# A change to a kernel

A Trainium2 kernel in raw Bass. Each change is traced through the code before it is run; then its result is given, and at the end why.

## The inputs

From the reference program:

~~~python
kernel_name = 'mk_conv_preact_d4_conv_nhwc128_r2_9071e2'
~~~

The reference program's inputs, by name, type and shape:

~~~text
x: float32 [16, 48, 48, 64]
L0_conv_Wf: float32 [64, 132]
L0_conv_bf: float32 [132]
L0_conv_k0: float32 [3, 3, 1, 64]
L0_conv_k1: float32 [5, 5, 1, 64]
L0_conv_k2: float32 [7, 7, 1, 64]
L0_conv_Wh: float32 [64, 64]
L0_conv_bh: float32 [64]
L0_conv_gamma: float32 [64]
L0_conv_beta: float32 [64]
L0_conv_Wp: float32 [64, 64]
L0_conv_bp: float32 [64]
L1_conv_ln_w: float32 [64]
L1_conv_ln_b: float32 [64]
L1_conv_w1: float32 [512, 64]
L1_conv_w2: float32 [64, 256]
L2_conv_A_kernel: float32 [64, 7, 7]
L2_conv_B_kernel: float32 [64, 7, 7]
L2_conv_gate_A_kernel: float32 [64, 7, 7]
L2_conv_gate_B_kernel: float32 [64, 7, 7]
L2_conv_W_out: float32 [64, 64]
L2_conv_b_out: float32 [64]
L3_conv_kernel: float32 [3, 3, 64, 64]
L3_conv_bias: float32 [64]
L3_conv_offset_w: float32 [3, 3, 64, 18]
L3_conv_offset_b: float32 [18]
~~~

## The kernel

This version passes the check below. Parts that the changes do not touch are left out, as marked.

~~~python
import concourse.bass as bass
from concourse import mybir
from collections import namedtuple
from contextlib import ExitStack
FP32 = mybir.dt.float32
BF16 = mybir.dt.bfloat16
I32 = mybir.dt.int32
U32 = mybir.dt.uint32
ALU = mybir.AluOpType
ACT = mybir.ActivationFunctionType
AX = mybir.AxisListType
B, H, W, C = 16, 48, 48, 64
# ... lines 13 to 15 left out
NR = H // 2
# ... lines 17 to 38 left out
NI = 4
# ... lines 40 to 70 left out
class Tensors:
    def __init__(self, nc, ctx, ins, out):
        def sb(name, shape, dt=FP32):
            return ctx.enter_context(nc.sbuf_tensor(name, shape, dt))
# ... lines 75 to 112 left out
def phase_prep(nc, T):
    I = T.ins
    with ExitStack() as ctx:
        def sb(name, shape, dt=FP32):
            return ctx.enter_context(nc.sbuf_tensor(name, shape, dt))
        S = sems(nc, ctx, "p_load p_taps p_const p_dve p_pe p_zero p_pad p_toep p_iota")
# ... lines 119 to 335 left out
class GroupNorm:
    USES = 4 * NI
    def __init__(self, nc, ctx, T):
        def sb(name, shape):
            return ctx.enter_context(nc.sbuf_tensor("gn_" + name, shape, FP32))
# ... lines 341 to 348 left out
        self.S = sems(nc, ctx, "gn_squared gn_reduced gn_summed gn_var gn_std")
    def use(self, G, stage, m):
        return G * self.USES + stage * NI + m
# ... lines 352 to 384 left out
    def rows(self, ap, np_, tiles):
        return bc(ap[0:np_, :], [np_, tiles, C], 1)
# ... lines 387 to 400 left out
        last = nc.tensor.matmul(ps, lhs_of(off), rhs_of(off), start=(k == 0), stop=(off == reach))
    return last
class Stages:
    COUNT = 6
    def __init__(self, nc, ctx):
        self.sem = sems(nc, ctx, "stage").stage
# ... lines 407 to 410 left out
class StageA:
    STEPS = [12, 4, 4] + [12, 8, 7] * (NI - 1) + [8, 6, 6] + [1, 1, 1]
# ... lines 413 to 416 left out
        self.S = sems(nc, ctx, "a_x_in0 a_x_in1 a_used a_xn a_xt_full a_xt_free a_q_full a_c_full a_q_free a_c_free a_q_out0 a_q_out1")
# ... lines 418 to 429 left out
    def sp(self, sp, G, k):
        nc, T, S = self.nc, self.T, self.S
        k, p = divmod(k, 3)
        if p:
            return
        x_in, q_out = (S.a_x_in0, S.a_x_in1), (S.a_q_out0, S.a_q_out1)
        def load(m):
            pair_dma(nc, sp, self.xs[:, m % 2, :, :], self.xd, G * NI + m, x_in[m % 2], True)
        def store(m):
            sp.wait_ge(S.a_q_free, 16 * G + 4 * m + 4)
            pair_dma(nc, sp, self.qs[:, m % 2, :, :], self.qd, G * NI + m, q_out[m % 2], False)
        if k == 0:
            self.st.enter(sp, G, 0)
            for u in range(2):
                sp.dma_start(self.xs[W:PITCH, u, :, :].rearrange("p r c -> p (r c)"), T.zgap[:, 0:NR * C]).then_inc(x_in[u], 16)
            load(0)
            load(1)
        if 1 <= k <= 2:
            sp.wait_ge(S.a_used, NI * G + k)
            load(k + 1)
        if k >= 2:
            store(k - 2)
        if k == 5:
# ... lines 453 to 459 stand in the diff
        m = k - 1
        if k == 0 and p == 0:
            self.st.enter(act, G, 0)
# ... lines 463 to 468 stand in the diff
                ps = self.pst[g % 2]
                nc.scalar.activation(self.xt[:, 4 * g:4 * g + 4, :], ps, ACT.Copy)
                for h in (0, PITCH):
# ... lines 472 to 479 stand in the diff
            for g in (0, 1) if p == 1 else (2, 3):
                act.wait_ge(S.a_q_full, 16 * G + 4 * m + g + 1)
# ... lines 482 to 487 stand in the diff
    def pe(self, pe, G, k):
        nc, T, S, gn = self.nc, self.T, self.S, self.gn
        k, p = divmod(k, 3)
        m = k - 1
        if k == 0 and p == 0:
            self.st.enter(pe, G, 0)
        if 1 <= k <= NI and p == 0:
            pe.wait_ge(S.a_xn, NI * G + m + 1)
            for g in range(6):
                upto(pe, S.a_xt_free, 24 * G + 6 * m + g - 1)
                for i in range(4):
                    last = nc.tensor.transpose(self.pst[g % 2][:, i, :], self.xn[:, m % 2, 4 * g + i, :], T.ident[0:PP, 0:PP])
                last.then_inc(S.a_xt_full, 1)
        if k < NI and p == 0:
            gn.pe_sum(pe, self.psn, PP, gn.use(G, 0, k))
        if 1 <= k <= NI and p:
            for g in (0, 1) if p == 1 else (2, 3):
                pe.wait_ge(S.a_xt_free, 24 * G + 6 * m + -(-(6 * g + 6) // 4))
                upto(pe, S.a_q_free, 16 * G + 4 * m + g)
                for i in range(6):
                    last = nc.tensor.matmul(self.psq[:, i, :], self.xt[:, 6 * g + i, :], T.wf[:, 0:C + 4], start=True, stop=True)
                last.then_inc(S.a_q_full, 1)
                if g < 3:
                    pe.wait_ge(S.a_xt_free, 24 * G + 6 * m + 2 * g + 2)
                    upto(pe, S.a_c_free, 12 * G + 3 * m + g)
                    for i in range(8):
                        last = nc.tensor.matmul(self.psc[:, i, :], self.xm[:, 8 * g + i, :], T.wf[:, C + 4:2 * C + 4], start=True, stop=True)
                    last.then_inc(S.a_c_full, 1)
        if k == NI and p == 2:
            pe.wait_ge(S.a_q_full, 16 * (G + 1))
            self.st.leave(pe)
    def dve(self, dve, link, G, k):
        nc, T, S, gn, v = self.nc, self.T, self.S, self.gn, self.nc.vector
        x_in = (S.a_x_in0, S.a_x_in1)
        k, p = divmod(k, 3)
        m = k - 1
        i = gn.use(G, 0, min(k, NI - 1))
        if k == 0 and p == 0:
            self.st.enter(dve, G, 0)
            v.memset(self.xn[:, :, :, C:C + 1], 1.0)
            v.memset(self.xm[:, :, W:PITCH], 0.0)
            v.memset(T.R[:, 0:C, :, 0:R0], 0.0)
            v.memset(T.R[:, 0:C, :, R0 + NR:R0 + NR + 2], 0.0)
        if k < NI and p == 0:
            dve.wait_ge(x_in[k % 2], 80 * G + 16 + 32 * (k // 2 + 1))
            gn.dve_sums(dve, PP, self.xs[:, k % 2, :, :], self.sq[:, :, :], i)
            gn.dve_var(dve, link, self.psn, PP, i)
        if 1 <= k <= NI and p:
            for g in (0, 1) if p == 1 else (2,):
                dve.wait_ge(S.a_c_full, 12 * G + 3 * m + g + 1)
                dst = T.R[:, 0:C, m, R0 + 8 * g:R0 + 8 * g + 8].rearrange("p c r -> p r c")
                v.tensor_copy(dst, self.psc).then_inc(S.a_c_free, 1)
        if k < NI and p == 2:
            gn.dve_scale(dve, link, PP, i)
            xu = self.xn[:, k % 2, :, 0:C]
            v.tensor_tensor(xu, self.xs[:, k % 2, :, :], gn.rows(gn.a, PP, NR), ALU.mult).then_inc(S.a_used, 1)
            dve.wait_ge(S.a_used, NI * G + k + 1)
            v.tensor_tensor(xu, xu, gn.rows(gn.d, PP, NR), ALU.add).then_inc(S.a_xn, 1)
        if k == NI and p == 2:
            dve.wait_ge(S.a_c_free, 12 * (G + 1))
            self.st.leave(dve)
class StageB:
    STEPS = [8] * 19
# ... lines 551 to 554 left out
        self.S = sems(nc, ctx, "b_t00 b_t01 b_t10 b_t11 b_t20 b_t21 b_gap b_halo b_c0 b_c1 b_c2 b_g0 b_g1 b_g2 b_mir b_acc b_mean b_ctx b_gt")
        S = self.S
# ... lines 557 to 567 left out
    def sp(self, sp, G, k):
        nc, T, S = self.nc, self.T, self.S
        def load(l, q):
            for hi in range(2):
                src = bass.AP(T.zl0.tensor, T.zl0.offset + ORG + PITCH * (1 - hi) - (W - 1) + BASE0[l] * PITCH + 4 * q * ZL0,
                              [[1, W], [ZL0, 4], [1, LB[l]]])
                dst = halves(self.tt[:, q % 2, OB[l]:OB[l] + 4 * LB[l]])[hi].rearrange("p (c t) -> p c t", c=4)
                sp.dma_start(dst, src).then_inc(self.t_in[l][q % 2], 16)
        if k == 0:
            self.st.enter(sp, G, 1)
            n = 2 * (OB[2] + 4 * LB[2])
            sp.dma_start(self.tt[W:PITCH, :, :].rearrange("p k t -> p (k t)"), T.zgap[:, 0:n]).then_inc(S.b_gap, 16)
            for q in range(2):
                for l in range(3):
                    load(l, q)
        for l in range(3):
            q = k + 1 - l
            if 2 <= q < 16:
                sp.wait_ge(self.full[l], 16 * G + q - 1)
                load(l, q)
        if k == 18:
            self.st.leave(sp)
    def pe(self, pe, G, k):
        nc, T, S = self.nc, self.T, self.S
        mid = slice(R0, R0 + NR)
# ... lines 593 to 610 left out
                    if l == 0:
                        return T.R[:, 4 * q + c, :, R0 + off:R0 + off + NR]
                    src = self.b1[:, q % 4, :, :] if l == 1 else self.b2[:, q % 3, :, :]
                    return src[:, NI * c:NI * c + NI, R0 + off:R0 + off + NR]
                last = conv_mms(nc, self.ps[l][:, NI * c:NI * c + NI, :], lhs, rhs, RD0[l])
            last.then_inc(self.full[l], 1)
        q = k - 2
        if 0 <= q < 16:
            upto(pe, S.b_acc, 16 * G + q - 1)
            nc.tensor.matmul(self.psm[q % 2], T.mirror[:, :], self.b2[:, q % 3, :, mid], start=True, stop=True).then_inc(S.b_mir, 1)
        if k == 18:
            pe.wait_ge(S.b_mean, 16 * (G + 1))
            for b in range(NI):
                last = nc.tensor.matmul(self.psg[:, b:b + 1], self.csum[:, :, b], T.onesp[:, 0:1], start=True, stop=True)
# ... lines 625 to 631 stand in the diff
            self.st.enter(act, G, 1)
        for l in range(3):
            q = k - l
            if not 0 <= q < 16:
                continue
            act.wait_ge(self.full[l], 16 * G + q + 1)
            if l == 0:
                upto(act, S.b_acc, 16 * G + q - 3)
                dst = self.b1[:, q % 4, :, mid]
            elif l == 1:
                upto(act, S.b_mir, 16 * G + q - 2)
                dst = self.b2[:, q % 3, :, mid]
            else:
# ... lines 645 to 650 stand in the diff
            act.wait_ge(S.b_gt, G + 1)
            self.st.leave(act)
    def dve(self, dve, link, G, k):
        nc, T, S, v = self.nc, self.T, self.S, self.nc.vector
        mid = slice(R0, R0 + NR)
        if k == 0:
            self.st.enter(dve, G, 1)
            for t in (self.b1, self.b2):
                v.memset(t[:, :, :, 0:R0], 0.0)
                last = v.memset(t[:, :, :, R0 + NR:NR + 4], 0.0)
            last.then_inc(S.b_halo, 1)
        q = k - 3
        if 0 <= q < 16:
            rc = T.R[:, 4 * q:4 * q + 4, :, mid]
            four = [PP, 4, NI, NR]
            def quad(t):
                return t.rearrange("p (c b) r -> p c b r", c=4)
            gate = [bc(T.R[:, C + 1 + l, :, mid], four, 1) for l in range(3)]
            x1, x3, pm = quad(self.b1[:, q % 4, :, mid]), quad(self.b3[:, q % 2, :, :]), quad(self.psm[q % 2])
            dve.wait_ge(S.b_g2, 16 * G + q + 1)
            v.tensor_reduce(self.csum[:, 4 * q:4 * q + 4, :].rearrange("p c b -> p (c b)"), self.b3[:, q % 2, :, :], AX.X, ALU.add).then_inc(S.b_mean, 1)
            link(v.tensor_tensor(rc, x1, gate[0], ALU.mult))
            dve.wait_ge(S.b_mir, 16 * G + q + 1)
            link(v.tensor_tensor(self.tmp[:, :, :, :], pm, gate[1], ALU.mult))
            link(v.tensor_tensor(rc, rc, self.tmp[:, :, :, :], ALU.add))
            link(v.tensor_tensor(self.tmp[:, :, :, :], x3, gate[2], ALU.mult))
            v.tensor_tensor(rc, rc, self.tmp[:, :, :, :], ALU.add).then_inc(S.b_acc, 1)
            dve.wait_ge(S.b_acc, 16 * G + q + 1)
        if k == 18:
            link(v.memset(T.R[:, C + 1, :, mid], 1.0))
            self.st.leave(dve)
class StageC:
    STEPS = [2, 8, 8, 4] + [8, 9, 12, 4] * (NI - 1) + [8, 1, 7, 1] + [1] * 4
# ... lines 684 to 687 left out
        self.S = sems(nc, ctx, "c_x_in0 c_x_in1 c_q_in0 c_q_in1 c_t_full c_t_free c_gw c_gwr c_m_full c_m_free c_xo c_sq c_var c_std c_aug c_x1 c_out0 c_out1")
# ... lines 689 to 708 left out
    def sp(self, sp, G, k):
        nc, T, S = self.nc, self.T, self.S
        k, p = divmod(k, 4)
        if p:
            return
        x_in, q_in, out = (S.c_x_in0, S.c_x_in1), (S.c_q_in0, S.c_q_in1), (S.c_out0, S.c_out1)
        def load_q(m):
            pair_dma(nc, sp, self.qs[:, m % 2, :, :], self.qd, G * NI + m, q_in[m % 2], True)
        def load_x(m):
            pair_dma(nc, sp, self.xs[:, m % 2, :, :], self.xd, G * NI + m, x_in[m % 2], True)
        if k == 0:
            self.st.enter(sp, G, 2)
            for u in range(2):
                for t, sem in ((self.qs, q_in), (self.xs, x_in)):
                    sp.dma_start(t[W:PITCH, u, :, :].rearrange("p r c -> p (r c)"), T.zgap[:, 0:NR * C]).then_inc(sem[u], 16)
            for u in range(2):
                load_q(u)
                load_x(u)
        if 1 <= k <= 2:
            sp.wait_ge(S.c_xo, NI * G + k)
            load_q(k + 1)
        if k >= 2:
            m = k - 2
            sp.wait_ge(S.c_x1, NI * G + m + 1)
            pair_dma(nc, sp, self.xs[:, m % 2, :, :], self.od, G * NI + m, out[m % 2], False)
            if m < 2:
                sp.wait_ge(out[m % 2], 64 * G + 32)
                load_x(m + 2)
        if k == 5:
            for u in range(2):
                sp.wait_ge(out[u], 64 * (G + 1))
            self.st.leave(sp)
    def pe(self, pe, G, k):
        nc, T, S = self.nc, self.T, self.S
# ... lines 743 to 764 left out
            for g in range(3):
                pe.wait_ge(S.c_t_free, 48 * G + t2 + 2 * g + 2)
                upto(pe, S.c_m_free, 24 * G + m2 + g - 1)
                for i in range(8):
                    last = nc.tensor.matmul(self.psm[(m2 + g) % 2][:, i, :], self.xt[:, 8 * g + i, :], T.wp[:, :], start=True, stop=True)
                last.then_inc(S.c_m_full, 1)
        if k < NI and p == 2:
            pe.wait_ge(S.c_gwr, NI * G + k + 1)
            for g in range(3):
                pe.wait_ge(S.c_t_free, 48 * G + t1 + 2 * g + 2)
                upto(pe, S.c_m_free, 24 * G + m1 + g - 1)
                for i in range(8):
                    last = nc.tensor.matmul(self.psm[(m1 + g) % 2][:, i, :], self.ct[:, 8 * g + i, :], T.wh[:, k % 2, :], start=True, stop=True)
                last.then_inc(S.c_m_full, 1)
# ... lines 779 to 798 stand in the diff
        if k < NI and p == 2:
            act.wait_ge(S.c_xo, NI * G + k + 1)
            nc.scalar.activation(self.sq[:, :, :], self.xo[:, u, :, 0:C], ACT.Square).then_inc(S.c_sq, 1)
        if k < NI and p == 3:
            act.wait_ge(S.c_var, NI * G + k + 1)
            nc.scalar.activation(self.rs[:, u, :], self.s2[:, u, :], ACT.Sqrt).then_inc(S.c_std, 1)
        if k == NI and p == 2:
            act.wait_ge(S.c_t_free, 48 * (G + 1))
            self.st.leave(act)
    def dve(self, dve, link, G, k):
        nc, T, S, v = self.nc, self.T, self.S, self.nc.vector
        x_in, q_in = (S.c_x_in0, S.c_x_in1), (S.c_q_in0, S.c_q_in1)
        k, p = divmod(k, 4)
        if k == 0 and p == 0:
# ... lines 813 to 847 left out
class StageL:
    HEAD = 3
    PER = 7
    STEPS = [17, 10, 14] + [14, 10, 10, 10, 10, 8, 12] * (NI - 1) + [14, 8, 6, 10, 10, 6, 8] + [1]
# ... lines 852 to 857 left out
        self.S = sems(nc, ctx, "l_in0 l_in1 l_xn l_sqh l_var l_std l_rstd l_ln l_hq l_tr_free l_tr_full l_ab_full l_relu l_fs l_gs l_g "
                               "l_gq l_o_full l_o_free l_x2 l_out0 l_out1")
# ... lines 860 to 878 left out
    def sp(self, sp, G, k):
        nc, T, S = self.nc, self.T, self.S
        lin, out = (S.l_in0, S.l_in1), (S.l_out0, S.l_out1)
        def load(m):
            with nc.allow_non_contiguous_dma(reason="256-byte rows"):
                sp.dma_start(self.xs[:, m % 2, :, :], self.sd[bass.ds(G * NI + m, 1), :, :, :].rearrange("a p j c -> (a p) j c")).then_inc(lin[m % 2], 16)
        if k == 0:
            self.st.enter(sp, G, 3)
            load(0)
            load(1)
        m, p = divmod(k - self.HEAD, self.PER)
        if k >= self.HEAD + self.PER and p == 0:
            m -= 1
            sp.wait_ge(S.l_x2, NI * G + m + 1)
            with nc.allow_non_contiguous_dma(reason="256-byte rows"):
                sp.dma_start(self.od[bass.ds(G * NI + m, 1), :, :, :].rearrange("a p j c -> (a p) j c"), self.xs[:, m % 2, :, :]).then_inc(out[m % 2], 16)
            if m + 2 < NI:
                sp.wait_ge(out[m % 2], 32 * G + 16)
                load(m + 2)
        if k == len(self.STEPS) - 1:
            for u in range(2):
                sp.wait_ge(out[u], 32 * (G + 1))
            self.st.leave(sp)
    def pe(self, pe, G, k):
        nc, T, S, gn = self.nc, self.T, self.S, self.gn
# ... lines 904 to 934 left out
        ahead = m < NI - 1
# ... lines 936 to 943 left out
        if p == 1 and ahead:
            gn.pe_sum(pe, self.psn, 128, gn.use(G, 1, m + 1))
        if p == 4:
            pe.wait_ge(S.l_gq, 2 * NI * G + 2 * m + 1)
            for q in range(3):
                g_transposes(m, q)
            products(m, 0)
        if p == 5:
            pe.wait_ge(S.l_gq, 2 * NI * G + 2 * m + 2)
            for q in range(3, 6):
                g_transposes(m, q)
        if p == 6:
            if ahead:
                h_transposes(m + 1)
            products(m, 1)
            products(m, 2)
# ... lines 960 to 966 stand in the diff
        def square(m):
            act.wait_ge(lin[m % 2], 32 * G + 16 * (m // 2 + 1))
            gn.act_square(act, self.xs[:, m % 2, :, :], self.sq[:, :, :], gn.use(G, 1, m))
        def square_h(m):
            act.wait_ge(S.l_xn, NI * G + m + 1)
            nc.scalar.activation(self.ex[:, :, :], self.xn[:, :, :], ACT.Square).then_inc(S.l_sqh, 1)
        def std_h(m):
            act.wait_ge(S.l_var, NI * G + m + 1)
            nc.scalar.activation(self.rs[:, :], self.s2[:, :], ACT.Sqrt).then_inc(S.l_std, 1)
        def layer_norm(m):
            act.wait_ge(S.l_rstd, NI * G + m + 1)
            for j in range(J):
                last = nc.scalar.activation(self.xn[:, j, :], self.xn[:, j, :], ACT.Identity, scale=self.rs[:, j:j + 1], bias=self.bs[:, j:j + 1])
            last.then_inc(S.l_ln, 1)
        def h_out(m):
            for q in range(J // 6):
                i = m * NT + q
                act.wait_ge(S.l_tr_full, NI * NT * G + i + 1)
                nc.scalar.activation(self.ht[:, 6 * q:6 * q + 6, :], self.ptr[i % 2], ACT.Copy).then_inc(S.l_tr_free, 1)
        def g_out(m, q):
            i = m * NT + J // 6 + q
            act.wait_ge(S.l_tr_full, NI * NT * G + i + 1)
            dst = self.gt[:, 3 * q:3 * q + 3, :, :].rearrange("p j a t -> p (j a) t")
            nc.scalar.activation(dst, self.ptr[i % 2], ACT.Copy).then_inc(S.l_tr_free, 1)
        def g_scaled(m, half):
            if half == 0:
                act.wait_ge(S.l_fs, NI * G + m + 1)
            for j in range(J // 2 * half, J // 2 * (half + 1)):
                last = nc.scalar.activation(self.g[:, j, :], self.g[:, j, :], ACT.Copy, scale=self.fs[:, j:j + 1])
            last.then_inc(S.l_gs, 1)
# ... lines 997 to 1028 stand in the diff
            layer_norm(m + 1)
# ... lines 1030 to 1040 stand in the diff
    def dve(self, dve, link, G, k):
        nc, T, S, gn, v = self.nc, self.T, self.S, self.gn, self.nc.vector
        lin = (S.l_in0, S.l_in1)
        shape = [128, J, C]
        xn = self.xn[:, :, :]
        def quantise(val, e, out, done):
            link(v.tensor_scalar(e.bitcast(I32), val.bitcast(I32), 0x7F800000, None, ALU.bitwise_and))
            link(v.tensor_scalar(e, e, 2.0 ** -6, 1.5 * 2.0 ** 20, ALU.max, ALU.mult))
            link(v.tensor_tensor(val, val, e, ALU.add))
            last = v.tensor_tensor(out, val, e, ALU.subtract)
            last.then_inc(done, 1) if done is not None else link(last)
        def sums(m):
            dve.wait_ge(lin[m % 2], 32 * G + 16 * (m // 2 + 1))
            gn.dve_sums(dve, 128, self.xs[:, m % 2, :, :], self.sq[:, :, :], gn.use(G, 1, m))
        def variance(m):
# ... lines 1056 to 1102 left out
        def result(m):
# ... lines 1104 to 1123 left out
        ahead = m < NI - 1
        if p == 0:
            g_of(m)
        if p == 1:
            if ahead:
                sums(m + 1)
            g_scale(m)
            if ahead:
                variance(m + 1)
        if p == 2 and ahead:
            normalise(m + 1)
        if p == 3:
            g_quantised(m, 0)
            if ahead:
# ... lines 1138 to 1140 left out
        if p == 5 and ahead:
            h_scaled(m + 1)
        if p == 6:
            if ahead:
                h_quantised(m + 1)
            result(m)
        if p == 6 and not ahead:
            self.st.leave(dve)
class StageD:
    STEPS = [14, 0, 0, 0] + [38, 0, 0, 0] + [9, 9, 9, 10] * NI + [12, 0, 0, 0]
# ... lines 1151 to 1154 left out
        self.S = sems(nc, ctx, "n_in0 n_in1 n_done n_out d_wd0 d_wd1 d_x0 d_x1 d_conv d_c d_e d_bt d_ga d_gc d_abs d_exp d_sp d_h d_at d_e2 d_zz")
        S = self.S
# ... lines 1157 to 1172 left out
        nc, T, S = self.nc, self.T, self.S
# ... lines 1174 to 1227 left out
    def pe(self, pe, G, k):
        nc, T, S, gn = self.nc, self.T, self.S, self.gn
# ... lines 1230 to 1257 left out
                rhs = self.px[:, m % 2, 0:BR:BR - 1, 0:BC_:BC_ - 1, ch]
                last = nc.tensor.matmul(self.pga[:, ch, :].rearrange("p (a b) -> p a b", a=2), self.wd[:, ch, 2, :], rhs, start=True, stop=True)
            if n == 1:
                last.then_inc(S.d_ga, 1)
                pe.wait_ge(S.d_ga, (NI + 1) * G + 1)
                pe.sem_inc(S.d_conv, 1)
        if n >= 2 and p == (0 if m == NI else 3):
            if m == NI:
                pe.wait_ge(S.d_gc, (NI + 1) * G + n - 1)
            for s in range(4):
                last = nc.tensor.transpose(self.pgt[:, s // 2, s % 2, :], self.gas[:, :, s], T.ident[0:WIN, 0:WIN])
            last.then_inc(S.d_ga, 1)
            pe.wait_ge(S.d_ga, (NI + 1) * G + n)
            if m < NI:
# ... lines 1272 to 1278 stand in the diff
        def square():
            act.wait_ge(self.x_in[k % 2], 64 * (NI // 2 * G + k // 2 + 1))
            if m >= 1:
                act.wait_ge(S.d_h, NI * G + m)
            gn.act_square(act, self.xs[k % 2][:, 3:NR + 3, :], self.sq, gn.use(G, 2, k))
        def gate(c):
            turn = 8 * (NI * G + m) + c
            act.wait_ge(S.d_c, turn + 1)
            upto(act, S.d_bt, turn - 1)
            nc.scalar.activation(self.eg[:, c % 2, :, :], self.psx[c % 2][:, :, 0:NPOS], ACT.Sigmoid).then_inc(S.d_e, 1)
        if k == 1 and p == 0:
# ... lines 1290 to 1298 stand in the diff
            if p == 2 and k < NI:
                gn.act_std(act, NH, gn.use(G, 2, k))
        if n >= 1 and p == (0 if m == NI else 3):
            act.wait_ge(S.d_ga, (NI + 1) * G + n)
            if n >= 2:
                for pr in range(2):
                    dst = apv(T.zz, (n - 2) * 96 + pr * 48 + 41, [list(T.zz.ap[0]), [PC, 2], [-2 * PC, PR], [-1, PC]])
                    got = self.pgt[:, pr, :, :]
                    src = apv(got, 0, [list(got.ap[0]), [WIN, 2], [HC, PR], [1, PC]])
                    last = nc.scalar.activation(dst, src, ACT.Sigmoid)
            if m < NI:
                last = nc.scalar.activation(self.gas[:, :, :], self.pga, ACT.Copy)
            last.then_inc(S.d_gc, 1)
        if 0 <= m < NI and p == 3:
# ... lines 1313 to 1328 left out
        nc, T, S, gn, v = self.nc, self.T, self.S, self.gn, self.nc.vector
# ... lines 1330 to 1383 left out
        T, S, v = self.T, self.S, self.nc.vector
# ... lines 1385 to 1389 left out
class StageF:
    STEPS = [10, 14, 6] + [16, 22, 6] + [22, 26, 6] * (NI - 2) + [16, 20, 6] + [12, 10, 8] + [1]
# ... lines 1392 to 1395 left out
        self.S = sems(nc, ctx, "f_in0 f_in1 f_pad f_one f_ta_full f_ta_free f_zz f_m_full f_m_free f_y_full f_y_free f_x3 f_xn f_dup f_off f_o_free "
                               "f_idx f_cw f_x3_out f_edge f_table f_i_out")
        S = self.S
# ... lines 1399 to 1416 left out
        self.py = bank(pb[3], 128, (J // 2, 54))
# ... lines 1418 to 1432 left out
    def sp(self, sp, G, k):
        nc, T, S = self.nc, self.T, self.S
# ... lines 1435 to 1481 left out
        if k == len(self.STEPS) - 1:
# ... lines 1483 to 1487 left out
    def pe(self, pe, G, k):
        nc, T, S, gn = self.nc, self.T, self.S, self.gn
# ... lines 1490 to 1536 left out
        new, mid, old = a < NI, 0 <= b < NI, 0 <= c < NI
        if p == 0:
            for g in range(8):
                if new:
# ... lines 1541 to 1545 left out
            if mid:
                x_turn(0)
                x_turn(1)
        if p == 1:
            if new:
                out_turn(0)
            if mid:
# ... lines 1553 to 1555 left out
            if new:
                out_turn(1)
            if mid:
                x_turn(3)
            if old:
                taps(1, 4, 9)
            if new:
                out_turn(2)
            if mid:
                x_turn(4)
                x_turn(5)
        if p == 2:
            if old:
                combine()
            if new:
                gn.pe_sum(pe, self.psn, NH, gn.use(G, 3, a))
# ... lines 1572 to 1578 stand in the diff
        def taps(half):
            act.wait_ge(S.f_y_full, 2 * (NI * G + c) + half + 1)
            upto(act, S.f_off, NI * G + c)
            dst = self.ys[:, :, J // 2 * half:J // 2 * half + J // 2, :].rearrange("p d t k -> p t d k")
            nc.scalar.activation(dst, self.py.rearrange("p t (d k) -> p t d k", d=3), ACT.Copy).then_inc(S.f_y_free, 1)
        def moves(g):
            if g == 0:
                if b < 2:
                    act.wait_ge(S.f_pad, 32 * (G + 1))
                else:
                    act.wait_ge(S.f_y_full, 2 * (NI * G + b - 1))
            act.wait_ge(S.f_ta_full, 56 * G + self.turn_x(b) + g + 1)
            def move(p0, shift, j0, j1, q0, qs):
                t = (self.xlr if shift else self.xc)[b % 2][p0:p0 + C, :]
                n = (NH - q0 + qs - 1) // qs
# ... lines 1594 to 1602 left out
                last = move(C, -1, 0, 4, 0, 1)
            else:
                move(C, -1, 1, 4, 0, 1)
                last = move(C, -1, 0, 1, 1, 2)
            last.then_inc(S.f_ta_free, 1)
        if k == 0:
            self.st.enter(act, G, 5)
        new, mid, old = a < NI, 0 <= b < NI, 0 <= c < NI
        if p == 0:
            if new:
                if a:
                    act.wait_ge(S.f_m_full, 3 * (NI * G + a))
                for g in range(8):
                    act.wait_ge(S.f_ta_full, 56 * G + self.turn_h(a) + g + 1)
                    base = (PR - 1 - g // 2) * W + PC - 1 - 3 * (g % 2)
# ... lines 1618 to 1640 stand in the diff
            nc.scalar.activation(self.xn[:, :, 1, :], self.xn[:, :, 0, :], ACT.Copy).then_inc(S.f_dup, 1)
        if k == len(self.STEPS) - 1:
            act.wait_ge(S.f_y_free, 2 * NI * (G + 1))
            self.st.leave(act)
    def dve(self, dve, link, G, k):
        nc, T, S, gn, v = self.nc, self.T, self.S, self.gn, self.nc.vector
        j, p = divmod(k, 3)
        xs = self.xs[:, j % 2, :, :]
        if k == 0:
            self.st.enter(dve, G, 5)
            v.memset(self.ht[C:C + 2, :], 1.0).then_inc(S.f_one, 1)
        if p == 0 and j < NI:
            dve.wait_ge(S.f_ta_free, 56 * G + self.turn_h(j) + 8)
            hd, zz = self.ht[0:C, :], T.zz[:, 96 * j:96 * j + 96].rearrange("c (a r b w) -> c a r b w", a=2, r=PR, b=2)
# ... lines 1655 to 1679 left out
        if k == len(self.STEPS) - 1:
            self.st.leave(dve)
    def places(self, dve, link, G, m):
        nc, T, S, v = self.nc, self.T, self.S, self.nc.vector
# ... lines 1684 to 1704 left out
class Deform:
    TILES = B * J
    PARTS = ((0, 4), (4, KK))
    NB = 2
    def __init__(self, nc, ctx, T, pv, pw, pc):
        def sb(name, shape, dt=FP32):
            return ctx.enter_context(nc.sbuf_tensor("e_" + name, shape, dt))
        self.nc, self.T = nc, T
        self.S = sems(nc, ctx, "e_i_in0 e_i_in1 e_xr_in0 e_xr_in1 e_cw e_g0a e_g0b e_g1a e_g1b e_vw e_add e_v_full e_v_free e_o_full e_res e_out e_one")
        S = self.S
# ... lines 1715 to 1729 left out
    def sp_begin(self, sp):
        sp.sem_inc(self.S.e_res, 1)
    def load(self, sp, i, F, tables, places):
        nc, T, S, f = self.nc, self.T, self.S, F.S
# ... lines 1734 to 1741 left out
        if i == 0:
            sp.wait_ge(S.e_res, 1)
# ... lines 1744 to 1747 left out
    def store(self, sp, i):
        nc, S = self.nc, self.S
        sp.wait_ge(S.e_res, 3 * (i + 1) + 1)
# ... lines 1751 to 1753 left out
        nc, T, S = self.nc, self.T, self.S
# ... lines 1755 to 1764 left out
    def pe_begin(self, pe):
        pe.sem_inc(self.S.e_v_full, 1)
        pe.wait_ge(self.S.e_one, 1)
    def products(self, pe, t):
        nc, T, S = self.nc, self.T, self.S
        pe.wait_ge(S.e_v_free, t + 1)
        if t % 6 == 0:
            pe.wait_ge(S.e_res, t // 6 + 1)
        o = self.pso[:, t % 6, :]
        for q in range(4):
            nc.tensor.matmul(o, self.vt[:, q, :], T.wk[:, q, :], start=(q == 0), stop=False)
        last = nc.tensor.matmul(o, self.vt5[:, :], T.wk5[:, :], start=False, stop=True)
        if t % 6 == 5:
            last.then_inc(S.e_o_full, 1)
    def turns(self, pe, t):
        nc, T, S = self.nc, self.T, self.S
        vw = self.vw[t % 2]
# ... lines 1782 to 1789 stand in the diff
                                        start=(a == 0), stop=(a == 1), is_transpose=True)
        last.then_inc(S.e_v_full, 1)
    def act_begin(self, act):
        pass
    def copy(self, act, t):
        nc, S = self.nc, self.S
        act.wait_ge(S.e_v_full, t + 2)
        nc.scalar.activation(self.vt[:, :, :], self.psv, ACT.Copy)
        nc.scalar.activation(self.vt5[0:C, :], self.psw, ACT.Copy).then_inc(S.e_v_free, 1)
    def dve_begin(self, dve):
        self.nc.vector.memset(self.vt5[C:C + 1, :], 1.0).then_inc(self.S.e_one, 1)
        dve.sem_inc(self.S.e_vw, 4)
    def weigh(self, dve, t):
        nc, S, v = self.nc, self.S, self.nc.vector
# ... lines 1804 to 1813 left out
        dve.wait_ge(S.e_v_full, t)
        for part, (k0, k1) in enumerate(self.PARTS):
            dve.wait_ge(self.gin[k][part], (t // self.NB + 1) * (k1 - k0) * 16)
            w = self.cwp[:, j % (J // 2), k0:k1, :]
            dst = self.vw[t % 2][:, :, k0:k1, :].rearrange("p a k c -> p k a c")
            v.tensor_tensor(dst, self.gb[k][:, 4 * k0:4 * k1, :].rearrange("p (k a) c -> p k a c", a=4),
                            bc(w, [128, k1 - k0, 4, C], 3), ALU.mult).then_inc(S.e_vw, 1)
        dve.wait_ge(S.e_vw, 2 * (t + 1) + 4)
        vw = self.vw[t % 2]
        v.tensor_tensor(vw[:, 0:2, :, :], vw[:, 0:2, :, :], vw[:, 2:4, :, :], ALU.add).then_inc(S.e_add, 1)
    def result(self, dve, r):
        S, v = self.S, self.nc.vector
        m, q = divmod(r, 3)
        u = m % 2
# ... lines 1828 to 1833 stand in the diff
    order = [(s, k, w) for s, stage in enumerate(stages) for k, w in enumerate(stage.STEPS) if w]
    early = next(i for i, (s, k, _) in enumerate(order) if isinstance(stages[s], StageD) and k == 0)
    at = next(i for i, (s, k, _) in enumerate(order) if isinstance(stages[s], StageL) and k == StageL.HEAD + 2 * StageL.PER + 2)
    return order[:at + 1] + [order[early]] + order[at + 1:early] + order[early + 1:]
def plan(stages, fstage):
    steps = sequence(stages)
    total = sum(w for _, _, w in steps)
    order, clock, due, tiles, ready, loaded, tables, stored, copies = [], 0.0, 0.0, 0, 0, 0, 0, 0, 0
    last = Deform.TILES - 1
# ... lines 1843 to 1862 stand in the diff
            store()
    def load():
        nonlocal loaded
        order.append(("load", loaded, tables, ready))
        loaded += 1
    def store():
        nonlocal stored
        order.append(("store", stored))
# ... lines 1871 to 1877 stand in the diff
                if fstage.placed(k) is not None:
                    if tiles == J * loaded:
                        due = clock
                    ready += 1
            space = total / Deform.TILES * NGRP if tables < B - NI + 1 else 9.0
            if loaded < ready and (loaded < 2 or tiles >= J * (loaded - 1) + 6):
                load()
# ... lines 1885 to 1891 stand in the diff
    with ExitStack() as ctx:
        pb = [ctx.enter_context(nc.psum_tensor(f"e_p{n}", [128, 512], FP32)) for n in ("v", "w", "c")]
        E = Deform(nc, ctx, T, *pb)
        gn = GroupNorm(nc, ctx, T)
        st = Stages(nc, ctx)
        T.R = ctx.enter_context(nc.sbuf_tensor("region", [PP, C + 4, NI, RW], FP32))
        flat = T.R[:, :, :, :].rearrange("p c b r -> p (c b r)")
        T.H = flat[0:NPAT, 0:NI * C * NPOS].rearrange("p (m c k) -> p m c k", m=NI, c=C)
        T.spare = flat[0:NH, NI * C * NPOS:NI * C * NPOS + NR * C].rearrange("p (j c) -> p j c", j=NR)
        T.gate = flat[0:NPAT, NI * C * NPOS + NR * C:NI * C * NPOS + NR * C + 16 * NPOS].rearrange("p (u c k) -> p u c k", u=2, c=8)
        T.zz = ctx.enter_context(nc.sbuf_tensor("d_zz", [C, NI * 96], FP32))[:, :]
        stages = []
        for name in "abcldf":
            with ExitStack() as tmp:
                p = [tmp.enter_context(nc.psum_tensor(f"{name}_p{k}", [128, 512], FP32)) for k in range(5)]
                args = {"a": (gn, p), "b": (p,), "c": (p,), "l": (gn, p), "d": (gn, p), "f": (gn, p)}[name]
                kind = {"a": StageA, "b": StageB, "c": StageC, "l": StageL, "d": StageD, "f": StageF}[name]
                stages.append(kind(nc, ctx, tmp, T, st, *args))
        order = plan(stages, stages[5])
        dve_links = nc.alloc_semaphore(name="links")
        block = ctx.enter_context(nc.Block())
        @block.sync
        def _(sp):
# ... lines 1915 to 1921 stand in the diff
                    E.store(sp, n)
            sp.wait_ge(E.S.e_out, 16 * B)
        @block.gpsimd
        def _(pool):
            for t in range(Deform.TILES):
                E.pool(pool, t)
        @block.tensor
        def _(pe):
# ... lines 1930 to 1936 stand in the diff
                    E.turns(pe, n)
        @block.scalar
# ... lines 1939 to 1945 stand in the diff
        def _(dve):
            link = Link(dve, dve_links)
# ... lines 1948 to 1954 stand in the diff
                    E.result(dve, n)
def build(nc, ins, out):
    with ExitStack() as ctx:
        T = Tensors(nc, ctx, ins, out)
        phase_prep(nc, T)
        body(nc, T)
_INS = ['x', 'L0_conv_Wf', 'L0_conv_bf', 'L0_conv_k0', 'L0_conv_k1', 'L0_conv_k2', 'L0_conv_Wh', 'L0_conv_bh',
        'L0_conv_gamma', 'L0_conv_beta', 'L0_conv_Wp', 'L0_conv_bp', 'L1_conv_ln_w', 'L1_conv_ln_b', 'L1_conv_w1',
        'L1_conv_w2', 'L2_conv_A_kernel', 'L2_conv_B_kernel', 'L2_conv_gate_A_kernel', 'L2_conv_gate_B_kernel',
        'L2_conv_W_out', 'L2_conv_b_out', 'L3_conv_kernel', 'L3_conv_bias', 'L3_conv_offset_w', 'L3_conv_offset_b']
def kernel(**inputs):
    import numpy as _np
    import concourse.bacc as _bacc
    from concourse import mybir as _mybir
# ... lines 1969 to 1979 left out
~~~

## The check

Each version is built for the chip and then run in the instruction-level simulator with its race detector on. The run must end, and the outputs must be finite and agree with the reference within bounds. A version can fail by a data race, a semaphore race, a deadlock, NaN or inf, wrong values, a read of memory that it has not written, or a refusal by the build. The simulator fills memory that was never written with NaN and refuses most reads of bytes that still belong to an earlier tile.

## Change 1, to the kernel above

~~~diff
--- before.py
+++ after.py
@@ -453,7 +453,7 @@
             for u in range(2):
                 sp.wait_ge(q_out[u], 64 * (G + 1))
             self.st.leave(sp)
-    def act(self, act, G, k):
+    def act(self, act, G, k, between):
         nc, T, S, gn = self.nc, self.T, self.S, self.gn
         x_in, q_out = (S.a_x_in0, S.a_x_in1), (S.a_q_out0, S.a_q_out1)
         k, p = divmod(k, 3)
@@ -463,6 +463,8 @@
         if k < NI and p == 0:
             act.wait_ge(x_in[k % 2], 80 * G + 16 + 32 * (k // 2 + 1))
             gn.act_square(act, self.xs[:, k % 2, :, :], self.sq[:, :, :], gn.use(G, 0, k))
+            if k == 0:
+                between()
         if 1 <= k <= NI and p == 0:
             for g in range(6):
                 act.wait_ge(S.a_xt_full, 24 * G + 6 * m + g + 1)
@@ -472,8 +474,12 @@
                     dst = apv(self.xm[:, :, :], 4 * g * PP + h + W - 1, [list(self.xm[:, :, :].ap[0]), [PP, 4], [-1, W]])
                     last = nc.scalar.activation(dst, ps[:, :, h:h + W], ACT.Copy)
                 last.then_inc(S.a_xt_free, 1)
+                if g == 0:
+                    between()
         if k < NI and p == 1:
             gn.act_std(act, PP, gn.use(G, 0, k))
+        if k > NI or (k == 0 and p):
+            between()
         if 1 <= k <= NI and p:
             if m >= 2 and p == 1:
                 act.wait_ge(q_out[m % 2], 64 * G + 32)
@@ -482,6 +488,8 @@
                 dst = T.R[:, C:C + 4, m, R0 + 6 * g:R0 + 6 * g + 6].rearrange("p c r -> p r c")
                 nc.scalar.activation(dst, self.psq[:, :, C:C + 4], ACT.Copy)
                 nc.scalar.activation(self.qs[:, m % 2, 6 * g:6 * g + 6, :], self.psq[:, :, 0:C], ACT.Copy).then_inc(S.a_q_free, 1)
+                if g % 2 == 0:
+                    between()
         if k == NI and p == 2:
             act.wait_ge(S.a_q_free, 16 * (G + 1))
             self.st.leave(act)
@@ -625,7 +633,7 @@
             last.then_inc(S.b_ctx, 1)
             pe.wait_ge(S.b_ctx, G + 1)
             self.st.leave(pe)
-    def act(self, act, G, k):
+    def act(self, act, G, k, between):
         nc, T, S = self.nc, self.T, self.S
         mid = slice(R0, R0 + NR)
         if k == 0:
@@ -645,6 +653,7 @@
                 upto(act, S.b_acc, 16 * G + q - 1)
                 dst = self.b3[:, q % 2, :, :]
             nc.scalar.activation(dst, self.ps[l], ACT.Gelu).then_inc(self.done[l], 1)
+        between()
         if k == 18:
             act.wait_ge(S.b_ctx, G + 1)
             nc.scalar.activation(T.gw[:, :, C], self.psg, ACT.Gelu, scale=2.0).then_inc(S.b_gt, 1)
@@ -779,20 +788,25 @@
         if k == NI and p == 2:
             pe.wait_ge(S.c_m_full, 24 * (G + 1))
             self.st.leave(pe)
-    def act(self, act, G, k):
+    def act(self, act, G, k, between):
         nc, T, S = self.nc, self.T, self.S
         k, p = divmod(k, 4)
         if k == 0 and p == 0:
             self.st.enter(act, G, 2)
+        if not (1 <= k <= NI and p == 0 or k < NI and p == 1):
+            between()
         if 1 <= k <= NI and p == 0:
             t2 = self.turns(k, True, 6)
             for g in range(6):
                 act.wait_ge(S.c_t_full, 48 * G + t2 + g + 1)
                 nc.scalar.activation(self.xt[:, 4 * g:4 * g + 4, :], self.pst[g % 2][0:C + 1, :, :], ACT.Copy).then_inc(S.c_t_free, 1)
+                if g == 0:
+                    between()
         u, t1 = k % 2, self.turns(k, False, 6)
         if k < NI and p == 1:
             act.wait_ge(S.c_gw, NI * G + k + 1)
             nc.scalar.activation(T.wh[C:C + 1, u, :], self.psw[C:C + 1, 0:C], ACT.Copy).then_inc(S.c_gwr, 1)
+            between()
             for g in range(6):
                 act.wait_ge(S.c_t_full, 48 * G + t1 + g + 1)
                 nc.scalar.activation(self.ct[:, 4 * g:4 * g + 4, :], self.pst[g % 2], ACT.Copy).then_inc(S.c_t_free, 1)
@@ -960,7 +974,7 @@
         if p == 6 and not ahead:
             pe.wait_ge(S.l_o_full, 3 * NI * (G + 1))
             self.st.leave(pe)
-    def act(self, act, G, k):
+    def act(self, act, G, k, between):
         nc, T, S, gn = self.nc, self.T, self.S, self.gn
         NT = J // 6 + J // 3
         lin = (S.l_in0, S.l_in1)
@@ -997,32 +1011,43 @@
         if k == 0:
             self.st.enter(act, G, 3)
             square(0)
+            between()
             gn.act_std(act, 128, gn.use(G, 1, 0))
         if k == 1:
+            between()
             square_h(0)
             std_h(0)
         if k == 2:
             layer_norm(0)
             h_out(0)
+            between()
         m, p = divmod(k - self.HEAD, self.PER)
+        if m == NI:
+            between()
         if k < self.HEAD or m == NI:
             return
         ahead = m < NI - 1
+        if p == 3 or p == 6 and not ahead:
+            between()
         if p == 0:
             for j in range(J):
                 act.wait_ge(S.l_ab_full, NI * J * G + J * m + j + 1)
                 upto(act, S.l_g, NI * J * G + J * m + max(j - 2, 0))
                 nc.scalar.activation(self.ra[:, j % 3, :], self.pab[j % 3][:, 0, :], ACT.Relu).then_inc(S.l_relu, 1)
+                if j == 0:
+                    between()
             if ahead:
                 square(m + 1)
         if p == 1:
             if ahead:
                 gn.act_std(act, 128, gn.use(G, 1, m + 1))
+            between()
         if p == 2:
             g_scaled(m, 0)
             if ahead:
                 square_h(m + 1)
             g_scaled(m, 1)
+            between()
             if ahead:
                 std_h(m + 1)
         if p == 3 and ahead:
@@ -1030,11 +1055,16 @@
         if p == 4:
             for q in range(3):
                 g_out(m, q)
+                if q == 0:
+                    between()
         if p == 5:
             for q in range(3, 6):
                 g_out(m, q)
+                if q == 3:
+                    between()
         if p == 6 and ahead:
             h_out(m + 1)
+            between()
         if p == 6 and not ahead:
             act.wait_ge(S.l_tr_free, NI * NT * (G + 1))
             self.st.leave(act)
@@ -1272,7 +1302,7 @@
                 pe.sem_inc(S.d_conv, 1)
         if k == NI + 2 and p == 0:
             self.st.leave(pe)
-    def act(self, act, G, k):
+    def act(self, act, G, k, between):
         nc, T, S, gn = self.nc, self.T, self.S, self.gn
         k, p = divmod(k, 4)
         m, n = k - 2, k - 1
@@ -1290,9 +1320,13 @@
             self.st.enter(act, G, 4)
         if k < 2 and p == 0:
             square()
+        if not 0 <= m < NI:
+            between()
+        if k < 2 and p == 0:
             gn.act_std(act, NH, gn.use(G, 2, k))
         if 0 <= m < NI:
             gate(2 * p)
+            between()
             gate(2 * p + 1)
             if p == 0 and k < NI:
                 square()
@@ -1572,7 +1606,7 @@
         if k == len(self.STEPS) - 1:
             pe.wait_ge(S.f_off, NI * (G + 1))
             self.st.leave(pe)
-    def act(self, act, G, k):
+    def act(self, act, G, k, between):
         nc, T, S, gn = self.nc, self.T, self.S, self.gn
         j, p = divmod(k, 3)
         a, b, c = j, j - 1, j - 2
@@ -1618,23 +1652,34 @@
                     hd = self.ht[0:C, :]
                     dst = apv(hd, base, [list(hd.ap[0]), [-1, 3], [PR * W, BR], [PC, BC_]])
                     nc.scalar.activation(dst, self.pth[g % 2], ACT.Copy, bias=1e-6 * 255.0 / 256.0, scale=255.0 / 256.0).then_inc(S.f_ta_free, 1)
+                    if g == 0:
+                        between()
             if old:
                 taps(0)
+                if not new:
+                    between()
             if mid:
                 moves(0)
                 moves(1)
         if p == 1:
+            if not mid and new:
+                between()
             if mid:
                 moves(2)
+                between()
                 moves(3)
             if old:
                 taps(1)
+                if not mid:
+                    between()
             if new:
                 act.wait_ge(S.f_x3, NI * G + a + 1)
                 gn.act_square(act, self.xs[:, a % 2, :, :], self.sq[:, :, :], gn.use(G, 3, a))
             if mid:
                 moves(4)
                 moves(5)
+        if p == 2 or k == len(self.STEPS) - 1:
+            between()
         if p == 2 and new:
             gn.act_std(act, NH, gn.use(G, 3, a))
             act.wait_ge(S.f_xn, NI * G + a + 1)
@@ -1782,8 +1827,6 @@
         pe.wait_ge(S.e_add, t + 1)
         for q in range(5):
             nq = min(2, KK - 2 * q)
-            if q == 4 and t % 6 == 0:
-                pe.wait_ge(S.e_res, t // 6 + 1)
             dst = self.psv[:, q, :] if q < 4 else self.psw
             for a in range(2):
                 last = nc.tensor.matmul(dst, vw[:, a, 2 * q:2 * q + nq, :].rearrange("p k c -> p (k c)"), T.ident[:, :],
@@ -1828,6 +1871,7 @@
         if q == 0:
             dve.wait_ge(self.xr_in[u], 16 * (m // 2 + 1))
         dve.wait_ge(S.e_o_full, r + 1)
+        dve.wait_ge(S.e_v_free, min(6 * r + 7, self.TILES))
         xr = self.xr[:, u, 6 * q:6 * q + 6, :]
         v.tensor_tensor(xr, xr, self.pso, ALU.add).then_inc(S.e_res, 1)
 def sequence(stages):
@@ -1843,20 +1887,22 @@
     def copy():
         nonlocal copies
         if copies < min(tiles - 1, last + 1):
-            order.append(("copy", copies))
             copies += 1
+            return copies - 1
     def tile(t):
         nonlocal tiles
+        c = copy()
+        if c is not None:
+            order.append(("copy", c))
+        if t >= 3 and (t - 3) % 6 == 5:
+            order.append(("result", (t - 3) // 6))
         if t <= last:
             order.append(("weigh", t))
-        if t >= 2:
+        if 2 <= t <= last + 2:
             order.append(("products", t - 2))
-            if (t - 2) % 6 == 5:
-                order.append(("result", (t - 2) // 6))
         if 1 <= t <= last + 1:
             order.append(("turns", t - 1))
         tiles = t + 1
-        copy()
         if loaded < ready and (loaded < 2 or tiles >= J * (loaded - 1) + 6):
             load()
         if tiles >= J * (stored + 1) + 5:
@@ -1871,7 +1917,7 @@
         stored += 1
     for g in range(NGRP):
         for s, k, w in steps:
-            order.append(("stage", s, g, k))
+            order.append(("stage", s, g, k, copy()))
             clock += w
             if stages[s] is fstage:
                 tables += fstage.table_of(k) is not None
@@ -1885,7 +1931,7 @@
             while tiles < J * loaded and due <= clock:
                 tile(tiles)
                 due += space
-    while tiles <= last + 2:
+    while tiles <= last + 3:
         tile(tiles)
     return order + [("store", B - 1)]
 def body(nc, T):
@@ -1915,7 +1961,7 @@
             E.sp_begin(sp)
             for kind, n, *more in order:
                 if kind == "stage":
-                    stages[n].sp(sp, *more)
+                    stages[n].sp(sp, *more[:2])
                 elif kind == "load":
                     E.load(sp, n, stages[5], *more)
                 elif kind == "store":
@@ -1930,7 +1976,7 @@
             E.pe_begin(pe)
             for kind, n, *more in order:
                 if kind == "stage":
-                    stages[n].pe(pe, *more)
+                    stages[n].pe(pe, *more[:2])
                 elif kind == "products":
                     E.products(pe, n)
                 elif kind == "turns":
@@ -1939,7 +1985,8 @@
         def _(act):
             for kind, n, *more in order:
                 if kind == "stage":
-                    stages[n].act(act, *more)
+                    g, k, tile = more
+                    stages[n].act(act, g, k, lambda: tile is not None and E.copy(act, tile))
                 elif kind == "copy":
                     E.copy(act, n)
         @block.vector
@@ -1948,7 +1995,7 @@
             E.dve_begin(dve)
             for kind, n, *more in order:
                 if kind == "stage":
-                    stages[n].dve(dve, link, *more)
+                    stages[n].dve(dve, link, *more[:2])
                 elif kind == "weigh":
                     E.weigh(dve, n)
                 elif kind == "result":
~~~

### Trace

1. The diff, in order.
   - StageA, B, C, L, D and F `act` gain `between`, called inside steps.
   - `turns` loses the `e_res` wait before the `psw` write.
   - `Deform.result` gains `dve.wait_ge(S.e_v_free, min(6 * r + 7, self.TILES))`.
   - `plan`: `copy()` returns an index. `tile` puts copy first, then `result` one tile later than before, and `products` gets an upper bound. Stage entries carry a copy index, and the tail runs to `last + 3`.
   - `body`: SP, PE and DVE slice `more[:2]`; ACT passes a lambda that runs `E.copy`.
   - Touched state: `psv`, `psw`, `pso`, `vt`, `vt5`, and semaphores `e_v_free`, `e_v_full`, `e_res`, `e_o_full`.

2. Is `between()` called exactly once per stage step? Zero calls lose a copy; two calls duplicate an `e_v_free` increment.
   - A (18 steps): k=0,p=0 uses `if k == 0`. k=0,p=1,2 and k=5 use `if k > NI or (k == 0 and p)`. k=1..4,p=0 uses g=0, p=1 uses g=0 of (0,1), and p=2 uses g=2 of (2,3). One each.
   - B: one call after the `for l` loop, which `continue` cannot skip.
   - C: the guard `not (1 <= k <= NI and p == 0 or k < NI and p == 1)` excludes exactly the two cases that call later. One each.

3. The same count for L, D and F.
   - L: k=0,1,2 call once, with m=-1, then return. k=31 gives m=4 and calls once. p=0 uses j=0, p=1 and p=2 once, p=3 by the early line, p=4 uses q=0, p=5 uses q=3. p=6 splits on `ahead`. One each.
   - D: k=0,1,6 by `not 0 <= m < NI`; k=2..5 once between the two gates at each p. Zero-weight steps are not in `order`.
   - F: p=0 has j=0..3 by `new`, g=0, and j=4,5 by `old` and not `new`. k=18 is caught by the `len(self.STEPS) - 1` test. p=1 has j=0 by `not mid and new`, j=1..4 by `mid`, j=5 by `old` and not `mid`. p=2 once. No step is missed or doubled.

4. Run `plan`. At tile t, `tiles` equals t, so `copies < t - 1` allows indices up to t-2.
   - Tiles 0 and 1 emit no copy, and tile 1 emits turns 0. If no stage step took it, tile 2 emits copy 0 before products 0.
   - A stage step after tile t may carry copy t-1, whose turns t-1 was emitted in tile t. Later steps get None.
   - By induction copy t-2 is emitted by the time tile t emits products t-2.
   - With 16 images and three results of six tiles per image, `last` is 287. Tile 288 emits turns 287, tile 289 copy 287 and products 287, tile 290 result 47, since (290-3)%6 is 5. `2 <= t <= last + 2` stops a product 288.

5. Is `psv` overwritten before it is copied? `turns` has no printed wait on `e_v_free`. In tile t, products t-2 precedes turns t-1 on PE and waits `e_v_free >= t-1`, which is copy t-2 done. That closes it.
   The other direction, copy c writing `vt` while products c-1 reads it: copy waits `e_v_full >= c+2`, which is turns c. The Trainium skill (TensorE) states that MATMULs complete in program order, and products c-1 precedes turns c, so it is done.

6. The removed wait suggests `psw` shares a bank with `pso`. The allocation lines are left out, so take the worst case of one bank. Can DVE's read of `pso` meet a PE write or an ACT read there?
   - Result r waits `e_o_full >= r+1` and copies 0..6r+6 finished. Hence turns 6r+6, which copy 6r+6 waited for, is also finished.
   - PE's next access is products 6r+6. It waits `e_res >= (6r+6)//6 + 1 = r+2`, which is result r done, since `sp_begin` gave 1.
   - Turns 6r+7 follows that on PE, and copy 6r+7 follows turns 6r+7.
   So the bank is DVE's alone during the result. For r=47 the bound is min(289, 288)=288, and nothing follows. The Trainium skill (PSUM) makes any two engines on one bank and quadrant a collision; here no pair remains.

7. Does turns 6r+6, now run before result r, damage the held sums? Its `start=(a == 0)` clears written-bits over the bank, not data. Each `pso` group opens and closes inside one `products` call, so none is open. Turns 6r+1 already ran beside finished columns.

8. Does result r wait on something later in the order? It sits in tile 6r+8 after copy 6r+6. That copy needs turns 6r+6 (tile 6r+7), which needs weigh 6r+6 (tile 6r+6). `e_o_full` comes from products 6r+5 in tile 6r+7. All are earlier.
   Weigh 6r+8 needs `e_v_full >= 6r+8`, which turns 6r+6 provides.

9. A copy now sits mid-step, so could ACT's waits before it need work other engines issue only after a tile that needs that copy?
   - A: g=0 of p=0 needs PE of the same step; p=1 needs PE of the same step and `q_out` from SP's store at step k=m, earlier.
   - B: `b_acc >= q-1` with q=k-2 needs DVE step k-1.
   - L: p=1 needs variance of DVE p=1; p=2 needs normalise of DVE p=2; p=4 and p=5 need PE of the same step; p=6 needs `h_transposes(m + 1)` and `h_quantised(m + 1)` in the same step.
   - F: j=5,p=1 needs PE `taps(1, 4, 9)` in p=1.
   No printed wait points forward. Some producers in C, D, L's head and F are left out and stay unguessed.

10. SP side. Image i's last result is r=3i+2, in tile 18i+20. Store i is emitted when `tiles >= 18(i+1)+5`, at the end of tile 18i+22, so it is after. Load i+2 comes at tiles 18i+24 at the earliest, after store i. The final store 15 still comes from the return line, because tiles ends at 291, below 293.

11. Semaphores. `e_v_free` has only ACT increments. `e_res` takes SP's 1 first: products 0 waits for it, and result 0 depends on products 5, so the first DVE increment is still ordered after it without the old wait in `turns`.
    Unpacking: load's two extras are untouched; the lambda runs within its own iteration, so late binding of `tile` is harmless.

12. Weighing: no fault was found. The riskiest new access is turns 6r+6 writing `psw` before result r reads `pso`. It is closed by `dve.wait_ge(S.e_v_free, min(6 * r + 7, self.TILES))` together with `pe.wait_ge(S.e_res, t // 6 + 1)` in `products`. The remaining risk is a forward wait among the left-out lines. The forecast is a pass.

Verdict before the run: it passes the check (chance of passing: 88 in 100).

### Result

The version passed the check. It also gave the right result on a Trainium2 chip.

## Why change 1 passed

A near version failed with a data race:

~~~text
PsumBankConflict: PSUM bank conflict (core 0): DVE READ(e_pw) and the earlier Activation READ(e_pw) both use PSUM bank 1, partitions 0-31, and nothing orders them: the earlier instruction is Activation instruction #796 and engine DVE is only synchronized with Activation instructions through #792.
Prior Instruction I-32698 : ACT Activation out=[dt.float32@e_vt5_set:[[128, 64], [1, 128]]] in=[dt.float32@e_pw_set:[[512, 64], [1, 128]], 0, 1, 0] func=ActivationFunctionType.Copy  update:S[e_v_free]++1
[cut]
~~~

From that version to this one:

~~~diff
--- before.py
+++ after.py
@@ -1872,5 +1872,5 @@
             dve.wait_ge(self.xr_in[u], 16 * (m // 2 + 1))
         dve.wait_ge(S.e_o_full, r + 1)
-        dve.wait_ge(S.e_v_full, min(6 * r + 8, self.TILES + 1))
+        dve.wait_ge(S.e_v_free, min(6 * r + 7, self.TILES))
         xr = self.xr[:, u, 6 * q:6 * q + 6, :]
         v.tensor_tensor(xr, xr, self.pso, ALU.add).then_inc(S.e_res, 1)
~~~

The tightest place is `e_pw`, which the message shows holding both what ACT's copy into `e_vt5` reads and what DVE's `result` reads. The change removes `pe.wait_ge(S.e_res, t // 6 + 1)` from `turns`. In the earlier passing kernel that wait held back the `psw` write of turns 6r+6, and so copy 6r+6, until result r was done.

Now copy 6r+6 comes before result r, and `dve.wait_ge(S.e_v_free, min(6 * r + 7, self.TILES))` is met only when that copy has finished. The next users, products 6r+6 and then turns 6r+7, stay behind `e_res >= r+2`.

The near version waited on `e_v_full >= 6r+8`. `pe_begin` gives 1 and turns t brings the count to t+2, so that value means turns 6r+6 is done. Copy 6r+6 waits for exactly the same value, so one signal released both readers with no order between them. The message names this pair: the DVE read and the Activation read feeding `e_vt5`, bank 1, partitions 0-31, DVE synchronised only through #792 while the copy is #796.

The deciding rule is the message's bank check. The Trainium skill (PSUM) agrees: two engines on one bank and quadrant collide, reads against reads included. The near version on the chip: not run.

The trace in hindsight. The forecast was right. Step 6 decided it: result r waits for copies 0..6r+6, and PE's next access waits for `e_res >= r+2`. Step 6 took one shared bank as a worst case because the allocation is left out; the message settles this, since both reads are of `e_pw` in bank 1. Step 9 left some producers in C, D, L's head and F unseen; the passing run shows no deadlock there.

To carry over. When a change lets a PSUM bank's next write and copy run ahead of another engine's read of that bank, check that the read waits for the copying engine's completion, not for the producer signal that releases the copy as well. Two reads by different engines already collide.
